# Two routed expert layers around top-k attention, with residual sums

A Trainium2 kernel in Tile, and a series of changes to it. Each change is traced through the code, then its result is given.

The eight blocks form two groups of four, and each group passes a routed expert layer, a top-32 attention and a second expert layer. `norm` writes normalized rows to DRAM and router logits to `r.lgs`; `route` turns them into 39 tiles of 128 slots, with a source row and a destination row per slot and an expert offset per tile. The main loop walks 4 stages of 39 tiles: an indirect load on the gpsimd queue, matmuls on the PE with weights picked by offset, Silu and copies on the scalar engine, products on the vector engine, and a scatter into `r.ys`. Norms, shared experts, routing and attention are Python generators; `Beside` emits them in queue order between the tile steps, against a budget of estimated microseconds. Tile slots and the dependencies between accesses of one tile order the engines under `tc.manual_schedule()`.

## The inputs

The reference program's inputs, by name, type and shape:

~~~text
L0_attn_x: float32 [8, 512, 128]
L0_attn_Wq: float32 [128, 128]
L0_attn_bq: float32 [128]
L0_attn_Wk: float32 [128, 128]
L0_attn_bk: float32 [128]
L0_attn_Wv: float32 [128, 128]
L0_attn_bv: float32 [128]
L0_attn_gamma: float32 [128]
L0_attn_beta: float32 [128]
L0_ffn_ln_gamma: float32 [128]
L0_ffn_ln_beta: float32 [128]
L0_ffn_router_w: float32 [8, 128]
L0_ffn_gate_up_w: float32 [8, 768, 128]
L0_ffn_down_w: float32 [8, 128, 384]
L0_ffn_shared_gate_up_w: float32 [256, 128]
L0_ffn_shared_down_w: float32 [128, 128]
~~~

## The kernel

This version passes the check below.

~~~python
from contextlib import ExitStack
import concourse.bass as bass
import concourse.tile as tile
from concourse import mybir
from concourse.masks import make_identity
from concourse._compat import with_exitstack
F32 = mybir.dt.float32
F16 = mybir.dt.float16
U32 = mybir.dt.uint32
I32 = mybir.dt.int32
AF = mybir.ActivationFunctionType
ALU = mybir.AluOpType
AX = mybir.AxisListType
P = 128
H = 128
NB = 8
W = 4
NE = 8
NF = 3
FF = NF * P
EW = 3 * FF
TOPK = 32
EPS = 1e-5
NEG_SLOPE = 0.01
TINY = 2.0**-126
TAKEN = -3.0e38
NG = 2
GB = NB // NG
GW = GB * W
GT = GW * P
NT = 2 * GT // P + NE - 1
NTP = (NT + 3) // 4 * 4
CH = 4
LAG = 4
LEAST = 1.5
HEAD = 1.0
AHEAD = 12
LAST = 5
BUDGET = (2.5, 4.2, 4.2, 2.5)
@with_exitstack
def kernel_body(
    ctx: ExitStack,
    tc: tile.TileContext,
    x: bass.AP,
    wqkvT: bass.AP,
    bqk: bass.AP,
    bv: bass.AP,
    attn_gamma: bass.AP,
    attn_beta: bass.AP,
    ffn_gb: bass.AP,
    router_wT: bass.AP,
    expert_w: bass.AP,
    sh_gate_upT: bass.AP,
    sh_downT: bass.AP,
    out: bass.AP,
):
    nc = tc.nc
    x_t = x.rearrange("b (w p) h -> b p w h", p=P)
    out_t = out.rearrange("b (w p) h -> b p w h", p=P)
    const = ctx.enter_context(tc.tile_pool(name="const", bufs=1))
    wts = ctx.enter_context(tc.tile_pool(name="wts", bufs=1))
    xpool = ctx.enter_context(tc.tile_pool(name="xpool", bufs=NB))
    grp = ctx.enter_context(tc.tile_pool(name="grp", bufs=2))
    one = ctx.enter_context(tc.tile_pool(name="one", bufs=1))
    front = ctx.enter_context(tc.tile_pool(name="front", bufs=GB))
    attn = ctx.enter_context(tc.tile_pool(name="attn", bufs=GB))
    work = ctx.enter_context(tc.tile_pool(name="work", bufs=2))
    small = ctx.enter_context(tc.tile_pool(name="small", bufs=2 * GB))
    hid = ctx.enter_context(tc.tile_pool(name="hid", bufs=3))
    gat = ctx.enter_context(tc.tile_pool(name="gat", bufs=4))
    ps_gu = ctx.enter_context(tc.tile_pool(name="ps_gu", bufs=3, space=bass.MemoryType.PSUM))
    ps_t = ctx.enter_context(tc.tile_pool(name="ps_t", bufs=1, space=bass.MemoryType.PSUM))
    ps_y = ctx.enter_context(tc.tile_pool(name="ps_y", bufs=1, space=bass.MemoryType.PSUM))
    ps_m = ctx.enter_context(tc.tile_pool(name="ps_m", bufs=3, space=bass.MemoryType.PSUM))
    dram = ctx.enter_context(tc.tile_pool(name="dram", bufs=1, space=bass.MemoryType.DRAM))
    xs = [xpool.tile([P, W, H], F32, tag="x", name=f"x_{b}") for b in range(NB)]
    for b in range(GB):
        nc.sync.dma_start(xs[b], x_t[b])
    gb = const.tile([P, 2], F32, tag="gb", name="gb")
    nc.sync.dma_start(gb, ffn_gb)
    rwT = const.tile([P, NE], F32, tag="rwT", name="rwT")
    nc.sync.dma_start(rwT, router_wT)
    gus = wts.tile([P, 2, P], F32, tag="gus", name="gu_sh")
    nc.sync.dma_start(gus, sh_gate_upT.rearrange("h (c f) -> h c f", f=P))
    dns = wts.tile([P, H], F32, tag="dns", name="dn_sh")
    nc.sync.dma_start(dns, sh_downT)
    for b in range(GB, NB):
        nc.sync.dma_start(xs[b], x_t[b])
    ew = wts.tile([P, NE * EW], F32, tag="ew", name="ew")
    for e in range(NE):
        nc.sync.dma_start(ew[:, e * EW : (e + 1) * EW], expert_w[e])
    wqkv = const.tile([P, 3, H], F32, tag="wqkv", name="wqkv")
    nc.sync.dma_start(wqkv, wqkvT.rearrange("t h o -> h t o"))
    bqk_sb = const.tile([P, 2], F32, tag="bqk", name="bqk_sb")
    nc.sync.dma_start(bqk_sb, bqk)
    bv_sb = const.tile([P, 1, H], F32, tag="bv", name="bv_sb")
    nc.sync.dma_start(bv_sb[:, 0, :], bv.to_broadcast([P, H]))
    ga_sb = const.tile([P, 1, H], F32, tag="ga", name="ga_sb")
    nc.sync.dma_start(ga_sb[:, 0, :], attn_gamma.to_broadcast([P, H]))
    be_sb = const.tile([P, 1, H], F32, tag="be", name="be_sb")
    nc.sync.dma_start(be_sb[:, 0, :], attn_beta.to_broadcast([P, H]))
    ident = const.tile([P, P], F32, tag="ident", name="ident")
    make_identity(nc, ident)
    mhalf = const.tile([P, GW], F32, tag="mhalf", name="mhalf")
    nc.gpsimd.memset(mhalf, -0.5)
    ones = const.tile([P, P], F32, tag="ones", name="ones")
    nc.gpsimd.memset(ones, 1.0)
    before = const.tile([P, P], F32, tag="before", name="before")
    nc.gpsimd.memset(before, 1.0)
    nc.gpsimd.affine_select(
        before, before, [[1, P]], ALU.is_gt, 0.0, base=0, channel_multiplier=-1
    )
    tri = const.tile([P, NE, NE], F32, tag="tri", name="tri")
    nc.gpsimd.memset(tri, 1.0)
    nc.gpsimd.affine_select(
        tri, tri, [[1, NE], [-1, NE]], ALU.is_ge, 0.0, base=0, channel_multiplier=0
    )
    zero = const.tile([1, H], F32, tag="zero", name="zero")
    nc.gpsimd.memset(zero, 0.0)
    def iota(name, shape, pattern, base=0, channel_multiplier=0, dtype=F32):
        t = const.tile(shape, dtype, tag=name, name=name)
        nc.gpsimd.iota(
            t, pattern, base=base, channel_multiplier=channel_multiplier,
            allow_small_or_imprecise_dtypes=True,
        )
        return t
    rev8 = iota("rev8", [P, 1, NE], [[0, 1], [-1, NE]], base=NE)
    lane = iota("lane", [P, 1, P], [[0, 1], [1, P]])
    tno = iota("tno", [P, 1, NTP], [[0, 1], [1, NTP]])
    fills = iota("fills", [P, 1, GW], [[0, 1], [P, GW]])
    toks = const.tile([P, 2, GW, 1], F16, tag="toks", name="toks")
    for k in range(2):
        sign = 1 - 2 * k
        nc.gpsimd.iota(
            toks[:, k], [[sign * P, GW], [0, 1]], base=sign, channel_multiplier=sign,
            allow_small_or_imprecise_dtypes=True,
        )
    spare = iota("spare", [P, NTP], [[P, NTP]], base=1 + 2 * GT, channel_multiplier=1)
    PAD = GW // 2
    csum = []
    for i in range(2):
        t = const.tile([P, PAD + GW, NE], F32, tag=f"cs{i}", name=f"csum_{i}")
        nc.gpsimd.memset(t[:, 0:PAD, :], 0.0)
        csum.append(t)
    def stats(src, name):
        st = small.tile([P, W, 6], F32, tag="st", name=f"st{name}")
        mv = small.tile([P, W, 2], F32, tag="mv", name=f"mv{name}")
        for w in range(W):
            nc.vector.bn_stats(st[:, w, :], src[:, w, :])
        for w in range(W):
            nc.vector.bn_aggr(mv[:, w, :], st[:, w, :])
        return mv
    def scales(mv, name, factor=1.0, eps=EPS):
        ve = small.tile([P, W], F32, tag="ve", name=f"ve{name}")
        nc.gpsimd.tensor_scalar(ve, mv[:, :, 1], factor, eps, ALU.mult, ALU.add)
        rstd = small.tile([P, W], F32, tag="rstd", name=f"rstd{name}")
        nc.gpsimd.tensor_tensor(rstd, ve, mhalf[:, 0:W], ALU.pow)
        return rstd
    def shifts(mv, rstd, name):
        nb = small.tile([P, W], F32, tag="nb", name=f"nb{name}")
        nc.vector.scalar_tensor_tensor(nb, mv[:, :, 0], -1.0, rstd, ALU.mult, ALU.mult)
        return nb
    def normalize(dst, src, mv, rstd):
        for w in range(W):
            nc.vector.tensor_scalar(
                dst[:, w, :], src[:, w, :], mv[:, w, 0:1], rstd[:, w : w + 1],
                ALU.subtract, ALU.mult,
            )
    def normalize_act(dst, src, rstd, nb):
        for w in range(W):
            nc.scalar.activation(
                dst[:, w, :], src[:, w, :], AF.Identity,
                bias=nb[:, w : w + 1], scale=rstd[:, w : w + 1],
            )
    def transposed(src, name, n=W):
        tp = ps_m.tile([P, W, P], F32, tag="m", name=name)
        for w in range(n):
            nc.tensor.transpose(tp[:, w, :], src[:, w, :], ident)
        return tp
    routed = {}
    class Routing:
        pass
    def begin(key, g):
        r = routed[key, g] = Routing()
        r.rows = dram.tile([1 + GT, H], F32, tag=f"n{key}{g}", name=f"rows_{key}_{g}")
        r.ys = dram.tile([1 + 2 * GT + NTP * P, H], F32, tag=f"y{key}{g}", name=f"ys_{key}_{g}")
        nc.sync.dma_start(r.rows[0:1, :], zero)
        r.lgs = grp.tile([P, GW, NE], F32, tag="lgs", name=f"lgs_{key}_{g}")
        r.nT, r.yg = {}, {}
    def norm(key, b):
        g, i = divmod(b, GB)
        r = routed[key, g]
        xb = xs[b]
        nm = f"_{key}_{b}"
        mv = stats(xb, nm)
        yield 1.3
        rstd = scales(mv, nm, 1.0 + EPS, EPS * EPS)
        yield 0.2
        nb = shifts(mv, rstd, nm)
        n = work.tile([P, W, H], F32, tag="n1", name=f"n1_{key}_{b}")
        normalize_act(n, xb, rstd, nb)
        rows_t = r.rows[1 : 1 + GT, :].rearrange("(b w p) h -> b p w h", p=P, w=W)
        nc.sync.dma_start(rows_t[i], n)
        yield 0.4
        tp = transposed(n, f"nTp_{key}_{b}")
        yield 0.2
        nT = r.nT[b] = front.tile([P, W, P], F32, tag="nT", name=f"nT_{key}_{b}")
        nc.scalar.activation(nT, tp, AF.Identity, bias=gb[:, 1:2], scale=gb[:, 0:1])
        yield 0.2
        lg = ps_m.tile([P, W, P], F32, tag="m", name=f"lg_{key}_{b}")
        for w in range(W):
            nc.tensor.matmul(lg[:, w, 0:NE], nT[:, w, :], rwT, start=True, stop=True)
        yield 0.4
        nc.vector.tensor_copy(r.lgs[:, i * W : (i + 1) * W, :], lg[:, :, 0:NE])
        yield 0.3
    def shared(key, b):
        g = b // GB
        xb, nT = xs[b], routed[key, g].nT[b]
        pg = ps_m.tile([P, W, P], F32, tag="m", name=f"pgs_{key}_{b}")
        nc.tensor.matmul(pg, gus[:, 0, :], nT, start=True, stop=True)
        yield 0.6
        s = work.tile([P, W, P], F32, tag="ss", name=f"ss_{key}_{b}")
        nc.scalar.activation(s, pg, AF.Silu)
        pu = ps_m.tile([P, W, P], F32, tag="m", name=f"pus_{key}_{b}")
        nc.tensor.matmul(pu, gus[:, 1, :], nT, start=True, stop=True)
        yield 0.6
        nc.vector.tensor_tensor(s, pu, s, ALU.mult)
        yield 0.7
        ysh = ps_m.tile([P, W, H], F32, tag="m", name=f"ysh_{key}_{b}")
        for w in range(W):
            nc.tensor.matmul(ysh[:, w, :], s[:, w, :], dns, start=True, stop=True)
        yield 0.6
        nc.vector.tensor_tensor(xb, ysh, xb, ALU.add)
        yield 0.7
    def route(key, g):
        r = routed[key, g]
        lgs = r.lgs
        full = [P, GW, NE]
        def big(tag):
            return one.tile(full, F32, tag=tag, name=f"{tag}_{key}_{g}")
        def col(tag):
            return one.tile([P, GW, 1], F32, tag=tag, name=f"{tag}_{key}_{g}")
        mx, sm, m0, m1, i0 = (col(t) for t in ("mx", "sm", "m0", "m1", "i0"))
        pr, eq, o0, o1 = (big(t) for t in ("pr", "eq", "o0", "o1"))
        nc.vector.tensor_reduce(mx[:, :, 0], lgs, AX.X, ALU.max)
        nc.vector.tensor_tensor(pr, lgs, mx.to_broadcast(full), ALU.subtract)
        nc.scalar.activation(pr, pr, AF.Exp)
        nc.vector.tensor_reduce(sm[:, :, 0], pr, AX.X, ALU.add)
        nc.vector.reciprocal(sm, sm)
        nc.vector.tensor_tensor(pr, pr, sm.to_broadcast(full), ALU.mult)
        nc.vector.scalar_tensor_tensor(pr, pr, TINY, pr, ALU.is_ge, ALU.mult)
        yield 0.9
        def first(o, m):
            nc.vector.tensor_reduce(m[:, :, 0], pr, AX.X, ALU.max)
            nc.vector.tensor_tensor(eq, pr, m.to_broadcast(full), ALU.is_equal)
            nc.vector.tensor_tensor(eq, eq, rev8.to_broadcast(full), ALU.mult)
            nc.vector.tensor_reduce(i0[:, :, 0], eq, AX.X, ALU.max)
            nc.vector.tensor_tensor(
                o, rev8.to_broadcast(full), i0.to_broadcast(full), ALU.is_equal
            )
        first(o0, m0)
        nc.vector.scalar_tensor_tensor(pr, o0, -4.0, pr, ALU.mult, ALU.add)
        yield 1.9
        first(o1, m1)
        yield 1.6
        a, c = csum
        own = big("own")
        nc.vector.tensor_tensor(own, o0, o1, ALU.add)
        nc.vector.tensor_copy(a[:, PAD:, :], own)
        step = 1
        while step < GW:
            nc.vector.tensor_tensor(
                c[:, PAD:, :], a[:, PAD:, :], a[:, PAD - step : PAD + GW - step, :], ALU.add
            )
            a, c = c, a
            step *= 2
        rank = ps_m.tile([P, W, P], F32, tag="m", name=f"rank_{key}_{g}")
        rank = rank.rearrange("p a b -> p (a b)")[:, 0 : (GW + 1) * NE]
        rank = rank.rearrange("p (w e) -> p w e", e=NE)
        nc.tensor.matmul(rank, ones, a[:, PAD - 1 :, :], start=True, stop=False)
        nc.tensor.matmul(rank[:, 0:GW, :], before, own, start=False, stop=True)
        yield 3.0
        cmp = one.tile([P, NE, GW], F32, tag="cmp", name=f"cmp_{key}_{g}")
        cnt = one.tile([P, NE, 1], F32, tag="cnt", name=f"cnt_{key}_{g}")
        nc.vector.tensor_copy(cnt[:, :, 0], rank[:, GW, :])
        nc.vector.tensor_tensor(
            cmp, cnt.to_broadcast([P, NE, GW]), fills.to_broadcast([P, NE, GW]), ALU.is_gt
        )
        tiles = one.tile([P, 1, NE], F32, tag="tiles", name=f"tiles_{key}_{g}")
        nc.vector.tensor_reduce(tiles[:, 0, :], cmp, AX.X, ALU.add)
        upto = one.tile([P, NE, NE], F32, tag="upto", name=f"upto_{key}_{g}")
        nc.vector.tensor_tensor(upto, tri, tiles.to_broadcast([P, NE, NE]), ALU.mult)
        end = one.tile([P, 1, NE], F32, tag="end", name=f"end_{key}_{g}")
        nc.vector.tensor_reduce(end[:, 0, :], upto, AX.X, ALU.add)
        base = one.tile([P, 1, NE], F32, tag="base", name=f"base_{key}_{g}")
        nc.vector.tensor_tensor(base, end, tiles, ALU.subtract)
        nc.vector.tensor_scalar(base, base, float(P), None, ALU.mult)
        yield 1.9
        at = big("at")
        nc.vector.tensor_tensor(at, rank[:, 0:GW, :], base.to_broadcast(full), ALU.add)
        posf = one.tile([P, 2, GW], F32, tag="posf", name=f"posf_{key}_{g}")
        for k, o in ((0, o0), (1, o1)):
            nc.vector.tensor_tensor(eq, o, at, ALU.mult)
            nc.vector.tensor_reduce(posf[:, k, :], eq, AX.X, ALU.add)
        pos = one.tile([P, 2 * GW, 1], U32, tag="pos", name=f"pos_{key}_{g}")
        nc.vector.tensor_copy(pos[:, :, 0], posf.rearrange("p k w -> p (k w)"))
        lo = one.tile([P, 2 * GW, 1], U32, tag="lo", name=f"lo_{key}_{g}")
        nc.vector.tensor_scalar(lo, pos, P - 1, None, ALU.bitwise_and)
        hi = one.tile([P, 2 * GW, 1], U32, tag="hi", name=f"hi_{key}_{g}")
        nc.vector.tensor_scalar(hi, pos, 7, None, ALU.logical_shift_right)
        yield 2.2
        hot = one.tile([P, 2 * GW, NTP], F16, tag="hot", name=f"hot_{key}_{g}")
        nc.vector.tensor_tensor(
            hot, tno.to_broadcast([P, 2 * GW, NTP]), hi.to_broadcast([P, 2 * GW, NTP]),
            ALU.is_equal,
        )
        for k in range(2):
            h = hot[:, k * GW : (k + 1) * GW, :]
            nc.vector.tensor_tensor(h, h, toks[:, k].to_broadcast([P, GW, NTP]), ALU.mult)
        yield 2.8
        inv = ps_m.tile([P, W, P], F32, tag="m", name=f"inv_{key}_{g}")
        inv = inv.rearrange("p a b -> p (a b)")[:, 0:NTP]
        part = 8
        for q in range(0, 2 * GW, part):
            lanes = work.tile([P, part, P], F16, tag="lanes", name=f"lanes_{key}_{g}_{q}")
            nc.vector.tensor_tensor(
                lanes, lane.to_broadcast([P, part, P]),
                lo[:, q : q + part, :].to_broadcast([P, part, P]), ALU.is_equal,
            )
            for j in range(part):
                i = q + j
                nc.tensor.matmul(
                    inv, lanes[:, j, :], hot[:, i, :], start=(i == 0), stop=(i == 2 * GW - 1)
                )
            yield 1.3
        r.src = grp.tile([P, NTP], U32, tag="src", name=f"src_{key}_{g}")
        signed = one.tile([P, NTP], F32, tag="signed", name=f"signed_{key}_{g}")
        nc.vector.tensor_copy(signed, inv)
        nc.vector.scalar_tensor_tensor(r.src, signed, -1.0, signed, ALU.mult, ALU.max)
        whose = one.tile([P, NTP, NE], F32, tag="whose", name=f"whose_{key}_{g}")
        nc.vector.tensor_tensor(
            whose, end.to_broadcast([P, NTP, NE]),
            tno.rearrange("p o t -> p t o").to_broadcast([P, NTP, NE]), ALU.is_le,
        )
        ex = one.tile([P, NTP], F32, tag="ex", name=f"ex_{key}_{g}")
        nc.vector.tensor_reduce(ex, whose, AX.X, ALU.add)
        r.off = grp.tile([P, NTP], I32, tag="off", name=f"off_{key}_{g}")
        nc.vector.tensor_scalar(r.off, ex, float(NE - 1), float(EW), ALU.min, ALU.mult)
        second = one.tile([P, NTP], F32, tag="second", name=f"second_{key}_{g}")
        nc.vector.tensor_scalar(second, signed, 0.0, float(GT), ALU.is_lt, ALU.mult)
        r.dst = grp.tile([P, NTP], U32, tag="dst", name=f"dst_{key}_{g}")
        nc.vector.tensor_tensor(second, second, r.src, ALU.add)
        nobody = one.tile([P, NTP], F32, tag="nobody", name=f"nobody_{key}_{g}")
        nc.vector.scalar_tensor_tensor(nobody, signed, 0.0, spare, ALU.is_equal, ALU.mult)
        nc.vector.tensor_tensor(r.dst, second, nobody, ALU.add)
        th = col("th")
        nc.vector.tensor_tensor(th, m0, m1, ALU.subtract)
        nc.scalar.activation(th, th, AF.Tanh, scale=0.5)
        r.gates = grp.tile([P, 2, GW], F32, tag="gates", name=f"gates_{key}_{g}")
        nc.vector.tensor_scalar(r.gates[:, 0, :], th[:, :, 0], 0.25, 0.25, ALU.mult, ALU.add)
        nc.vector.tensor_scalar(r.gates[:, 1, :], th[:, :, 0], -0.25, 0.25, ALU.mult, ALU.add)
        yield 1.3
    last_put = []
    apart = const.tile([1, 1], F32, tag="apart", name="apart")
    class Experts:
        def __init__(self, key, g):
            self.r, self.nm = routed[key, g], f"{key}_{g}"
            self.got, self.offs, self.hs, self.ps, self.ys = {}, {}, {}, {}, {}
            self.group = f"ys_{key}_{g}"
        def fetch(self, t):
            last_put.clear()
            c, j = divmod(t, CH)
            if j == 0:
                self.got[c] = gat.tile([P, CH, H], F32, tag="xg", name=f"xg_{self.nm}_{c}")
            nc.gpsimd.indirect_dma_start(
                self.got[c][:, j, :], None, self.r.rows,
                bass.IndirectOffsetOnAxis(ap=self.r.src[:, t : t + 1], axis=0),
            )
        def turn(self, c):
            n = min(CH, NT - c * CH)
            tp = transposed(self.got[c], f"xTp_{self.nm}_{c}", n)
            xT = gat.tile([P, CH, P], F32, tag="xT", name=f"xT_{self.nm}_{c}")
            nc.scalar.activation(
                xT[:, 0:n, :], tp[:, 0:n, :], AF.Identity, bias=gb[:, 1:2], scale=gb[:, 0:1]
            )
            _, vals = nc.values_load_multi_w_load_instructions(
                self.r.off[0:1, c * CH : c * CH + CH], engines=[mybir.EngineType.PE],
                min_val=0, max_val=(NE - 1) * EW,
                skip_runtime_bounds_check_because="clamped to the last expert's offset",
            )
            for j in range(n):
                self.offs[c * CH + j] = vals[j]
            self.got[c] = xT
        def up(self, t):
            xT = self.got[t // CH][:, t % CH, :]
            o = self.offs[t]
            pg = ps_gu.tile([P, FF], F32, tag="gu", name=f"pg_{self.nm}_{t}")
            nc.tensor.matmul(pg, xT, ew[:, bass.ds(o, FF)], start=True, stop=True)
            pu = ps_gu.tile([P, FF], F32, tag="gu", name=f"pu_{self.nm}_{t}")
            nc.tensor.matmul(pu, xT, ew[:, bass.ds(o + FF, FF)], start=True, stop=True)
            s = hid.tile([P, NF, P], F32, tag="s", name=f"s_{self.nm}_{t}")
            nc.scalar.activation(s.rearrange("p f t -> p (f t)"), pg, AF.Silu)
            self.hs[t], self.ps[t] = s, pu
        def mult(self, t):
            sf = self.hs[t].rearrange("p f t -> p (f t)")
            nc.vector.tensor_tensor(sf, self.ps.pop(t), sf, ALU.mult)
        def flip(self, t):
            s = self.hs[t]
            tp = ps_t.tile([P, NF, P], F32, tag="t", name=f"hTp_{self.nm}_{t}")
            for f in range(NF):
                nc.tensor.transpose(tp[:, f, :], s[:, f, :], ident)
            hT = hid.tile([P, NF, P], F32, tag="hT", name=f"hT_{self.nm}_{t}")
            nc.scalar.copy(hT, tp)
            self.hs[t] = hT
        def down(self, t):
            hT, o = self.hs.pop(t), self.offs[t]
            c, j = divmod(t, CH)
            if j == 0:
                self.ys[c] = ps_y.tile([P, CH, H], F32, tag="y", name=f"y_{self.nm}_{c}")
            for f in range(NF):
                nc.tensor.matmul(
                    self.ys[c][:, j, :], hT[:, f, :], ew[:, bass.ds(o + 2 * FF + f * H, H)],
                    start=(f == 0), stop=(f == NF - 1),
                )
        def bring(self, c):
            n = min(CH, NT - c * CH)
            yb = gat.tile([P, CH, H], F32, tag="yb", name=f"yb_{self.nm}_{c}")
            nc.scalar.copy(yb[:, 0:n, :], self.ys[c][:, 0:n, :])
            self.ys[c] = yb
        def put(self, t):
            c, j = divmod(t, CH)
            if last_put:
                nc.gpsimd.memset(apart, 0.0)
            last_put.append(t)
            put = nc.gpsimd.indirect_dma_start(
                self.r.ys, bass.IndirectOffsetOnAxis(ap=self.r.dst[:, t : t + 1], axis=0),
                self.ys[c][:, j, :], None,
            ).ins
            tc.declare_no_dep(put, group=self.group, reason="rows of other tokens")
            tc.add_to_no_dep_group(self.group, put)
    def load(key, b):
        g, i = divmod(b, GB)
        r = routed[key, g]
        yg = r.yg[b] = gat.tile([P, 2, W, H], F32, tag="yg", name=f"yg_{key}_{b}")
        ys_t = r.ys[1 : 1 + 2 * GT, :].rearrange("(k b w p) h -> b k p w h", k=2, p=P, w=W)
        for k in range(2):
            nc.sync.dma_start(yg[:, k], ys_t[i, k])
    def combine(key, b):
        g, i = divmod(b, GB)
        r = routed[key, g]
        xb = xs[b]
        yg = r.yg[b]
        for w in range(W):
            for k in range(2):
                q = i * W + w
                nc.vector.scalar_tensor_tensor(
                    xb[:, w, :], yg[:, k, w, :], r.gates[:, k, q : q + 1], xb[:, w, :],
                    ALU.mult, ALU.add,
                )
            if w % 2:
                yield 1.4
    def attention(b):
        xb = xs[b]
        h = attn.tile([P, W, H], F32, tag="h", name=f"ha_{b}")
        mv = stats(xb, f"_a_{b}")
        yield 1.3
        rstd = scales(mv, f"_a_{b}")
        yield 0.2
        normalize_act(h, xb, rstd, shifts(mv, rstd, f"_a_{b}"))
        nc.gpsimd.tensor_tensor(xb, xb, be_sb.to_broadcast([P, W, H]), ALU.add)
        yield 0.5
        tp = transposed(h, f"hTp_{b}")
        yield 0.3
        hT = attn.tile([P, W, P], F32, tag="a0", name=f"haT_{b}")
        nc.scalar.copy(hT, tp)
        yield 0.3
        qkT, pqk = [], []
        for i, s in enumerate("qk"):
            pq = ps_m.tile([P, W, P], F32, tag="m", name=f"p{s}_{b}")
            nc.tensor.matmul(pq, wqkv[:, i, :], hT, start=True, stop=True)
            yield 0.4
            t = attn.tile([P, W, P], F32, tag=f"a{i + 1}", name=f"{s}T_{b}")
            nc.scalar.activation(t, pq, AF.Identity, bias=bqk_sb[:, i : i + 1])
            qkT.append(t)
        pv = ps_m.tile([P, W, H], F32, tag="m", name=f"pv_{b}")
        for w in range(W):
            nc.tensor.matmul(pv[:, w, :], hT[:, w, :], wqkv[:, 2, :], start=True, stop=True)
        yield 0.4
        v = attn.tile([P, W, H], F32, tag="v", name=f"v_{b}")
        nc.vector.tensor_tensor(v, pv, bv_sb.to_broadcast([P, W, H]), ALU.add)
        psc = ps_m.tile([P, W, P], F32, tag="m", name=f"psc_{b}")
        for w in range(W):
            nc.tensor.matmul(psc[:, w, :], qkT[0][:, w, :], qkT[1][:, w, :], start=True, stop=True)
        yield 0.7
        sc = attn.tile([P, W, P], F32, tag="sc", name=f"sc_{b}")
        nc.scalar.activation(sc, psc, AF.Copy, scale=float(H) ** -0.5)
        yield 0.3
        tk = attn.tile([P, W, P], F32, tag="a0", name=f"tk_{b}")
        src = sc
        for r in range(TOPK // 8):
            m8 = small.tile([P, W, 8], F32, tag="am8", name=f"am8_{b}_{r}")
            for w in range(W):
                nc.vector.max(m8[:, w, :], src[:, w, :])
            if r == 0:
                nm = small.tile([P, W], F32, tag="nm", name=f"nm_{b}")
                nc.vector.tensor_scalar(nm, m8[:, :, 0], -1.0, None, ALU.mult)
            yield 0.9
            for w in range(W):
                nc.vector.match_replace(tk[:, w, :], m8[:, w, :], src[:, w, :], TAKEN)
            src = tk
            yield 1.1
            if r == 0:
                for w in range(W):
                    nc.scalar.activation(
                        sc[:, w, :], sc[:, w, :], AF.Exp, bias=nm[:, w : w + 1]
                    )
        nc.vector.scalar_tensor_tensor(sc, tk, TAKEN, sc, ALU.is_equal, ALU.mult)
        yield 0.7
        tp = transposed(sc, f"pTp_{b}")
        rs = small.tile([P, W, 1], F32, tag="rs", name=f"rs_{b}")
        nc.vector.tensor_reduce(rs[:, :, 0], sc, AX.X, ALU.add)
        nc.vector.reciprocal(rs, rs)
        yield 0.9
        pT = attn.tile([P, W, P], F32, tag="a1", name=f"pT_{b}")
        nc.scalar.copy(pT, tp)
        yield 0.3
        po = ps_m.tile([P, W, H], F32, tag="m", name=f"po_{b}")
        for w in range(W):
            nc.tensor.matmul(po[:, w, :], pT[:, w, :], v[:, w, :], start=True, stop=True)
        yield 0.4
        o = attn.tile([P, W, H], F32, tag="a2", name=f"o_{b}")
        for w in range(W):
            nc.scalar.activation(o[:, w, :], po[:, w, :], AF.Copy, scale=rs[:, w, :])
        yield 0.4
        nc.vector.scalar_tensor_tensor(o, o, NEG_SLOPE, o, ALU.mult, ALU.max)
        yield 0.7
        nc.gpsimd.tensor_tensor(o, o, h, ALU.add)
        yield 0.3
        mv = stats(o, f"_o_{b}")
        yield 1.3
        rstd = scales(mv, f"_o_{b}")
        yield 0.2
        normalize_act(o, o, rstd, shifts(mv, rstd, f"_o_{b}"))
        yield 0.4
        nc.gpsimd.tensor_tensor(o, o, ga_sb.to_broadcast([P, W, H]), ALU.mult)
        yield 0.3
        nc.vector.tensor_tensor(xb, xb, o, ALU.add)
        yield 0.7
    def chain(*gens):
        for g in gens:
            yield from g
    def together(gens, lag=0, least=0.0):
        live, n = dict(enumerate(gens)), 0
        while live:
            spent = 0.0
            for i in list(live):
                if n >= i * lag:
                    try:
                        cost = next(live[i])
                    except StopIteration:
                        del live[i]
                        continue
                    spent += cost
                    yield cost
            n += 1
            if live and spent < least:
                yield least - spent
    class Beside:
        def __init__(self):
            self.gens, self.credit = [], 0.0
        def add(self, gen):
            self.gens.append(gen)
        def step(self):
            while self.gens:
                try:
                    return next(self.gens[0])
                except StopIteration:
                    self.gens.pop(0)
            return None
        def spend(self, us):
            self.credit += us
            while self.credit > 0:
                cost = self.step()
                if cost is None:
                    self.credit = 0.0
                    return
                self.credit -= cost
        def drain(self, until=lambda: False):
            while not until() and self.step() is not None:
                pass
            self.credit = 0.0
    def blocks(g):
        return range(g * GB, (g + 1) * GB)
    beside = Beside()
    def attend(g):
        for b in blocks(g):
            load(0, b)
        begin(1, g)
        yield 2.0
        yield from together(
            (chain(combine(0, b), attention(b), norm(1, b)) for b in blocks(g)), LAG, LEAST
        )
        yield from route(1, g)
    def finish(g):
        for b in blocks(g):
            load(1, b)
        yield 2.0
        for b in blocks(g):
            yield from combine(1, b)
            nc.sync.dma_start(out_t[b], xs[b])
    def ready(gen, stage):
        yield from gen
        fetchable.add(stage)
    tc_guard = tc.manual_schedule()
    with tc_guard:
        for g in range(NG):
            begin(0, g)
        first = Beside()
        first.add(together(norm(0, b) for b in blocks(0)))
        first.drain()
        fetchable = set()
        nc.gpsimd.tensor_scalar(dns, dns, 0.5, None, ALU.mult)
        other = Beside()
        other.add(together((chain(shared(0, b), norm(0, b + GB)) for b in blocks(0)), 1))
        other.add(together((shared(0, b) for b in blocks(1)), 1))
        for _ in ready(route(0, 0), 0):
            other.spend(HEAD)
        stages = [(0, 0), (0, 1), (1, 0), (1, 1)]
        ex = []
        tiles = [(s, t) for s in range(len(stages)) for t in range(NT)]
        asked = 0
        def ask(n, upto):
            nonlocal asked
            while n and asked < min(upto, len(tiles)) and tiles[asked][0] in fetchable:
                s, t = tiles[asked]
                if s == len(ex):
                    ex.append(Experts(*stages[s]))
                ex[s].fetch(t)
                asked += 1
                n -= 1
        def chunk_of(i):
            s, t = tiles[i]
            return s, t // CH
        turned = set()
        def turn(i):
            if i < len(tiles) and chunk_of(i) not in turned:
                s, c = chunk_of(i)
                last = s * NT + min(NT, (c + 1) * CH)
                if last <= asked:
                    turned.add((s, c))
                    ex[s].turn(c)
        puts, brings = [], []
        def put(n):
            while n and puts:
                s, t = puts.pop(0)
                ex[s].put(t)
                n -= 1
        ask(AHEAD, AHEAD)
        beside.gens = other.gens
        beside.add(ready(route(0, 1), 1))
        for i in range(len(tiles) + 2):
            s, t = tiles[min(i, len(tiles) - 1)]
            if i < len(tiles):
                if t == NT - LAST and s + 1 < len(stages):
                    beside.drain(lambda: s + 1 in fetchable)
                ask(2, i + AHEAD)
                turn(i)
                ex[s].up(t)
            budget = BUDGET[s]
            for j in brings:
                ex[j[0]].bring(j[1])
            brings = []
            beside.spend(budget / 2)
            if i < len(tiles):
                ex[s].mult(t)
                turn(i + 2)
            if 1 <= i <= len(tiles):
                u, v = tiles[i - 1]
                ex[u].flip(v)
            put(1 if len(puts) <= CH else 2)
            beside.spend(budget / 2)
            if 2 <= i:
                u, v = tiles[i - 2]
                ex[u].down(v)
                if v % CH == CH - 1 or v == NT - 1:
                    c = v // CH
                    if v == NT - 1:
                        put(-1)
                        ex[u].bring(c)
                        for k in range(c * CH, NT):
                            ex[u].put(k)
                        if u == 0 or u == 1:
                            beside.add(ready(attend(u), u + 2))
                            beside.add(together((shared(1, b) for b in blocks(u)), 1))
                        if u == 2:
                            beside.add(finish(0))
                    else:
                        brings.append((u, c))
                        puts += [(u, k) for k in range(c * CH, (c + 1) * CH)]
        beside.drain()
        for _ in finish(1):
            pass
def kernel(**inputs):
    import numpy as np
    import concourse.bacc as bacc
    from concourse.bass_utils import run_bass_kernel_spmd
    a = {k: np.asarray(v) for k, v in inputs.items()}
    down = a["L0_ffn_down_w"].transpose(0, 2, 1).reshape(NE, NF, P, H).transpose(0, 2, 1, 3)
    arrays = {
        "x": a["L0_attn_x"],
        "wqkvT": np.stack([a["L0_attn_Wq"].T, a["L0_attn_Wk"].T, a["L0_attn_Wv"].T]),
        "bqk": np.stack([a["L0_attn_bq"], a["L0_attn_bk"]], axis=1),
        "bv": a["L0_attn_bv"][None],
        "attn_gamma": a["L0_attn_gamma"][None],
        "attn_beta": a["L0_attn_beta"][None],
        "ffn_gb": np.stack([a["L0_ffn_ln_gamma"], a["L0_ffn_ln_beta"]], axis=1),
        "router_wT": a["L0_ffn_router_w"].T,
        "expert_w": np.concatenate(
            [a["L0_ffn_gate_up_w"].transpose(0, 2, 1), down.reshape(NE, P, NF * H)], axis=2
        ),
        "sh_gate_upT": a["L0_ffn_shared_gate_up_w"].T,
        "sh_downT": a["L0_ffn_shared_down_w"].T,
    }
    arrays = {f"in_{k}": np.ascontiguousarray(v) for k, v in arrays.items()}
    nc = bacc.Bacc("TRN2", target_bir_lowering=False, num_devices=1)
    args = [
        nc.dram_tensor(k, v.shape, mybir.dt.from_np(v.dtype), kind="ExternalInput").ap()
        for k, v in arrays.items()
    ]
    out = nc.dram_tensor("out_x", a["L0_attn_x"].shape, F32, kind="ExternalOutput").ap()
    with tile.TileContext(nc) as tc:
        kernel_body(tc, *args, out)
    r = run_bass_kernel_spmd(nc, [arrays], core_ids=[0])
    return r.results[0]["out_x"]
~~~

## The check

Each version is built for the chip and then run in the instruction-level simulator with its race detector on. The run must end, and the outputs must be finite and agree with the reference within bounds. A version can fail by a data race (a PSUM bank conflict among them), a semaphore race, a deadlock, NaN or inf, wrong values, a read of memory that it has not written, or a refusal by the build. The simulator fills memory that was never written with NaN and refuses most reads of bytes that still belong to an earlier tile. Tile gives a tile its slot at its first write; tiles of one tag take their slots in the order in which the code first writes them, while other ready work may be reordered; a deadlock over slots is found when the kernel is built.

## Change 1, to the kernel above

~~~diff
--- before.py
+++ after.py
@@ -621,7 +621,8 @@
         fetchable = set()
         nc.gpsimd.tensor_scalar(dns, dns, 0.5, None, ALU.mult)
         other = Beside()
-        other.add(together((chain(shared(0, b), norm(0, b + GB)) for b in blocks(0)), 1))
+        other.add(together((chain(norm(0, b)) for b in blocks(1)), 1))
+        other.add(together((shared(0, b) for b in blocks(0)), 1))
         other.add(together((shared(0, b) for b in blocks(1)), 1))
         for _ in ready(route(0, 0), 0):
             other.spend(HEAD)
~~~

The change queues norm for the blocks of the second group ahead of shared for the blocks of the first, where the two had been chained per block. Two things are to be checked: whether each nT tile of the front pool can get one of its GB slots in the new order of first writes and reads, and whether r.lgs of the second group is complete before route(0, 1) reads it.

`front` has `bufs=GB`, four slots. `first.drain()` emits `norm(0, b)` for blocks 0 to 3, and each writes one `nT` tile, so all four slots are taken. Each tile is read by the `lg` matmuls of its norm and by the `pg` and `pu` matmuls of `shared(0, b)`; its slot is free only after the last of these.

`Beside.step` takes from `gens[0]` until it ends, and `gens[0]` is now `together((chain(norm(0, b)) for b in blocks(1)), 1)`. `nT_0_4` is thus written before any `shared(0, b)` is emitted, and it needs a slot that only such a `pu` matmul gives back. `pgs_0_0` has tag `m`, whose first writes follow code order; `lg_0_4` has that tag, stands earlier, and reads `nT_0_4`. So `nT_0_4` waits for `shared`, `shared` waits behind `lg_0_4`, and `lg_0_4` waits for `nT_0_4`.

The four norms fill columns 0 to 15 of `r.lgs`, and `beside.add(ready(route(0, 1), 1))` stands behind them, so that order is right. The circle over `nT` still stops the build.

Verdict: it deadlocks.

Result: the version deadlocked.

~~~text
DeadlockException: Deadlock detected!
Tile nT_0_4_471 (needed by I-472, InstActivation from kernel.py::208) is waiting for a slot of tag 'nT' of pool 'front' (bufs=4); all of that tag's slots are held by nT_0_0_298, nT_0_1_300, nT_0_2_302, nT_0_3_304.
If the tiles on a line above must be live at the same time, raise bufs= for their tag or give some of them another tag.
  line 732, in kernel: with tile.TileContext(nc) as tc:
~~~

## Change 2, to the kernel above

~~~diff
--- before.py
+++ after.py
@@ -691,8 +691,10 @@
                             ex[u].put(k)
                         if u == 0 or u == 1:
                             beside.add(ready(attend(u), u + 2))
-                            beside.add(together((shared(1, b) for b in blocks(u)), 1))
+                            if u == 1:
+                                beside.add(together((shared(1, b) for b in blocks(0)), 1))
                         if u == 2:
+                            beside.add(together((shared(1, b) for b in blocks(1)), 1))
                             beside.add(finish(0))
                     else:
                         brings.append((u, c))
~~~

The change queues shared(1, b) for the first group's blocks after attend(1), and for the second group's blocks just before finish(0). Two things are to be checked: whether every xs[b] has received its shared sum before finish stores it to out, and whether the nT tiles that norm(1, b) writes find free slots in front at their place in the queue.

`shared(1, b)` adds `ysh` into `xb`. The entry for blocks 0 to 3 is queued when `u == 1`, the entry for blocks 4 to 7 when `u == 2`, just ahead of `finish(0)`, and `finish(1)` runs after `beside.drain()`. `Beside.step` empties its queue front to back, so in code order every shared sum precedes the store to `out_t[b]`.

`front` gives `nT` four slots. `attend(0)` runs `norm(1, b)` for blocks 0 to 3 and fills all four. Their last readers are the `pg` and `pu` matmuls of `shared(1, b)`, which now stand behind `attend(1)`.

`attend(1)` itself runs `norm(1, b)` for blocks 4 to 7, so `nT_1_4` is a fifth tile and waits for a `pu` matmul of blocks 0 to 3. That matmul follows `pgs_1_0`, a tile of tag `m`. First writes of `m` follow code order, and `lg_1_4`, of the same tag, comes earlier and reads `nT_1_4`. Each waits for the next, and no slot of `nT` ever comes free.

Verdict: it deadlocks.

Result: the version deadlocked.

~~~text
DeadlockException: Deadlock detected!
Tile nT_1_4_5095 (needed by I-5096, InstActivation from kernel.py::208) is waiting for a slot of tag 'nT' of pool 'front' (bufs=4); all of that tag's slots are held by nT_1_0_3153, nT_1_1_3252, nT_1_2_3349, nT_1_3_3416.
If the tiles on a line above must be live at the same time, raise bufs= for their tag or give some of them another tag.
  line 733, in kernel: with tile.TileContext(nc) as tc:
~~~

## Change 3, to the kernel above

~~~diff
--- before.py
+++ after.py
@@ -258,15 +258,17 @@
             nc.vector.tensor_tensor(
                 o, rev8.to_broadcast(full), i0.to_broadcast(full), ALU.is_equal
             )
-        first(o0, m0)
+            yield 0.32
+        yield from first(o0, m0)
         nc.vector.scalar_tensor_tensor(pr, o0, -4.0, pr, ALU.mult, ALU.add)
-        yield 1.9
-        first(o1, m1)
-        yield 1.6
+        yield 0.32
+        yield from first(o1, m1)
         a, c = csum
         own = big("own")
         nc.vector.tensor_tensor(own, o0, o1, ALU.add)
+        yield 0.32
         nc.vector.tensor_copy(a[:, PAD:, :], own)
+        yield 0.32
         step = 1
         while step < GW:
             nc.vector.tensor_tensor(
~~~

The change makes first inside route a generator, called with yield from, and adds yields after the steps that select the experts and form own. Two things are to be checked: whether eq, i0, pr and the csum buffers stay untouched by other work emitted at the new yields, and whether both calls of first emit all their instructions before o0, o1, m0 and m1 are read.

`route(0, 0)` hands each yield to `other.spend(HEAD)`, which emits `shared` and `norm`; these use `ps_m`, `work`, `small`, `front`, `xs` and the second group's `r.lgs`. Later routes run as `gens[0]` of `beside`, beside the `Experts` steps, and the next route starts only when that generator ends. `eq`, `i0` and `pr` lie in pool `one` and `csum` in `const`, so they stay untouched.

Six spends of 1.0 now precede `rank`, which meets `ysh_0_0`, `pus_0_2` and `pgs_0_3` in the three `m` slots. The vector add that frees `ysh_0_0` needs nothing of `rank`. `ysh_0_1` then waits for the multiply on `pus_0_2`; the vector work ahead of it needs only the `rank` matmuls, which precede `ysh_0_1` on the PE. The slots turn over. A later route holds no `m` tile at any of the new yields.

`first` holds five vector instructions and then `yield 0.32`. `yield from first(o0, m0)` exhausts it before `nc.vector.scalar_tensor_tensor(pr, o0, -4.0` is emitted, and `yield from first(o1, m1)` before `own` is formed. `o0`, `o1`, `m0` and `m1` are complete ahead of every reader.

Verdict: it passes the check.

Result: the version passed the check.

## Change 4, to the kernel above

~~~diff
--- before.py
+++ after.py
@@ -314,19 +314,24 @@
             hot, tno.to_broadcast([P, 2 * GW, NTP]), hi.to_broadcast([P, 2 * GW, NTP]),
             ALU.is_equal,
         )
+        yield 1.5
         for k in range(2):
             h = hot[:, k * GW : (k + 1) * GW, :]
             nc.vector.tensor_tensor(h, h, toks[:, k].to_broadcast([P, GW, NTP]), ALU.mult)
-        yield 2.8
+            yield 0.8
         inv = ps_m.tile([P, W, P], F32, tag="m", name=f"inv_{key}_{g}")
         inv = inv.rearrange("p a b -> p (a b)")[:, 0:NTP]
-        part = 8
+        part, all_lanes = 8, []
         for q in range(0, 2 * GW, part):
-            lanes = work.tile([P, part, P], F16, tag="lanes", name=f"lanes_{key}_{g}_{q}")
+            lanes = gat.tile([P, part, P], F16, tag="lanes", name=f"lanes_{key}_{g}_{q}")
             nc.vector.tensor_tensor(
                 lanes, lane.to_broadcast([P, part, P]),
                 lo[:, q : q + part, :].to_broadcast([P, part, P]), ALU.is_equal,
             )
+            all_lanes.append(lanes)
+            yield 1.2
+        yield 1.0
+        for q, lanes in zip(range(0, 2 * GW, part), all_lanes):
             for j in range(part):
                 i = q + j
                 nc.tensor.matmul(
~~~

The change builds all lanes tiles first, in the gat pool instead of work, then issues the matmuls into inv in a second loop, with added yields. Two things are to be checked: whether gat has a slot for every lanes tile that is live before the first matmul reads one, and whether inv still accumulates each lanes and hot pair once under the right start and stop flags.

`range(0, 2 * GW, part)` is 0, 8, 16, 24, so a route builds four `lanes` tiles. `gat` has `bufs=4`, and a tag has its own slots apart from `xg`, `xT`, `yb` and `yg`. All four can therefore live before the first matmul. The next route begins after this generator ends, so its `lanes` writes wait only for matmuls already emitted.

In `route(0, 0)`, fourteen spends of 1.0 now precede the first `inv` matmul. By then only `ysh_0_3` of the first group's shared tiles is still to come; it is read before `nTp_0_4` appears, so `inv` shares the three `m` slots with one other tile at a time.

`zip` pairs each `q` with the tile built from `lo[:, q : q + part, :]`, and `i = q + j` runs 0 to 31 once. `start` holds at `i == 0` alone and `stop` at `i == 2 * GW - 1`. The tile behind `inv` is 512 fp32 per partition, one bank. By the Trainium skill's PSUM page a starting matmul clears bits only in its own bank, so work at the yields leaves the sum alone.

Verdict: it passes the check.

Result: the version passed the check.

## Change 5, on top of change 4

~~~diff
--- before.py
+++ after.py
@@ -33,7 +33,7 @@
 CH = 4
 LAG = 4
 LEAST = 1.5
-HEAD = 1.0
+HEAD = 0.3
 AHEAD = 12
 LAST = 5
 BUDGET = (2.5, 4.2, 4.2, 2.5)
@@ -84,21 +84,22 @@
     nc.sync.dma_start(gus, sh_gate_upT.rearrange("h (c f) -> h c f", f=P))
     dns = wts.tile([P, H], F32, tag="dns", name="dn_sh")
     nc.sync.dma_start(dns, sh_downT)
-    for b in range(GB, NB):
-        nc.sync.dma_start(xs[b], x_t[b])
     ew = wts.tile([P, NE * EW], F32, tag="ew", name="ew")
-    for e in range(NE):
-        nc.sync.dma_start(ew[:, e * EW : (e + 1) * EW], expert_w[e])
     wqkv = const.tile([P, 3, H], F32, tag="wqkv", name="wqkv")
-    nc.sync.dma_start(wqkv, wqkvT.rearrange("t h o -> h t o"))
     bqk_sb = const.tile([P, 2], F32, tag="bqk", name="bqk_sb")
-    nc.sync.dma_start(bqk_sb, bqk)
     bv_sb = const.tile([P, 1, H], F32, tag="bv", name="bv_sb")
-    nc.sync.dma_start(bv_sb[:, 0, :], bv.to_broadcast([P, H]))
     ga_sb = const.tile([P, 1, H], F32, tag="ga", name="ga_sb")
-    nc.sync.dma_start(ga_sb[:, 0, :], attn_gamma.to_broadcast([P, H]))
     be_sb = const.tile([P, 1, H], F32, tag="be", name="be_sb")
-    nc.sync.dma_start(be_sb[:, 0, :], attn_beta.to_broadcast([P, H]))
+    def load_rest():
+        for b in range(GB, NB):
+            nc.sync.dma_start(xs[b], x_t[b])
+        for e in range(NE):
+            nc.sync.dma_start(ew[:, e * EW : (e + 1) * EW], expert_w[e])
+        nc.sync.dma_start(wqkv, wqkvT.rearrange("t h o -> h t o"))
+        nc.sync.dma_start(bqk_sb, bqk)
+        nc.sync.dma_start(bv_sb[:, 0, :], bv.to_broadcast([P, H]))
+        nc.sync.dma_start(ga_sb[:, 0, :], attn_gamma.to_broadcast([P, H]))
+        nc.sync.dma_start(be_sb[:, 0, :], attn_beta.to_broadcast([P, H]))
     ident = const.tile([P, P], F32, tag="ident", name="ident")
     make_identity(nc, ident)
     mhalf = const.tile([P, GW], F32, tag="mhalf", name="mhalf")
@@ -272,17 +273,20 @@
             nc.vector.tensor_tensor(
                 c[:, PAD:, :], a[:, PAD:, :], a[:, PAD - step : PAD + GW - step, :], ALU.add
             )
+            yield 0.32
             a, c = c, a
             step *= 2
+        yield 1.0
         rank = ps_m.tile([P, W, P], F32, tag="m", name=f"rank_{key}_{g}")
         rank = rank.rearrange("p a b -> p (a b)")[:, 0 : (GW + 1) * NE]
         rank = rank.rearrange("p (w e) -> p w e", e=NE)
         nc.tensor.matmul(rank, ones, a[:, PAD - 1 :, :], start=True, stop=False)
         nc.tensor.matmul(rank[:, 0:GW, :], before, own, start=False, stop=True)
-        yield 3.0
+        yield 1.5
         cmp = one.tile([P, NE, GW], F32, tag="cmp", name=f"cmp_{key}_{g}")
         cnt = one.tile([P, NE, 1], F32, tag="cnt", name=f"cnt_{key}_{g}")
         nc.vector.tensor_copy(cnt[:, :, 0], rank[:, GW, :])
+        yield 0.2
         nc.vector.tensor_tensor(
             cmp, cnt.to_broadcast([P, NE, GW]), fills.to_broadcast([P, NE, GW]), ALU.is_gt
         )
~~~

The change moves the loads of the later xs blocks, ew, wqkv and the attention constants into a function load_rest, lowers HEAD, and adds and re-costs yields in route. Two things are to be checked: whether the csum buffers and own keep their values across the new yields until the rank matmuls read them, and whether load_rest's DMAs are issued before the first reads of their tiles.

After the memset that prepares `csum`, it and `own` are touched only by `route`; `other` emits `shared` and `norm` at the new yields, so the `rank` matmuls read them intact. `def load_rest():` is never called, so `xs[4]` is unwritten when `norm(0, 4)` reads it. That read stands later in the code than the point below.

`ps_m` has three `m` slots. Twenty spends of 0.3 precede the first `inv` matmul, with `ysh_0_0`, `pus_0_2` and `pgs_0_3` live. Spend 21 emits the add freeing `ysh_0_0`, and `inv` takes that slot. At spend 23 rounding in double precision leaves a credit of 2^-53, above zero, so `ysh_0_1` is emitted with 24 `inv` matmuls ahead and 8 behind.

`ysh_0_1` needs a slot. `nc.vector.tensor_copy(signed, inv)` frees `inv` after those 8, queued behind `ysh_0_1`. The multiply on `pus_0_2` stands behind that copy, and VectorE is a strict FIFO by the Trainium skill's PSUM page. `pgs_0_3` waits for `ss_0_3`; of two `ss` slots, `ss_0_1` is read by `ysh_0_1` itself.

Verdict: it deadlocks.

Result: the version deadlocked.

~~~text
DeadlockException: Deadlock detected!
Tile ysh_0_1_442 (needed by I-443, InstMatmult from kernel.py::232) is waiting for a slot of tag 'm' of pool 'ps_m' (bufs=3); all of that tag's slots are held by inv_0_0_402, pgs_0_3_415, pus_0_2_409.
If the tiles on a line above must be live at the same time, raise bufs= for their tag or give some of them another tag.
  line 740, in kernel: with tile.TileContext(nc) as tc:
~~~

## Change 6, to the kernel above

~~~diff
--- before.py
+++ after.py
@@ -342,24 +342,33 @@
             whose, end.to_broadcast([P, NTP, NE]),
             tno.rearrange("p o t -> p t o").to_broadcast([P, NTP, NE]), ALU.is_le,
         )
+        yield 0.5
         ex = one.tile([P, NTP], F32, tag="ex", name=f"ex_{key}_{g}")
         nc.vector.tensor_reduce(ex, whose, AX.X, ALU.add)
+        yield 0.5
         r.off = grp.tile([P, NTP], I32, tag="off", name=f"off_{key}_{g}")
         nc.vector.tensor_scalar(r.off, ex, float(NE - 1), float(EW), ALU.min, ALU.mult)
+        yield 0.32
         second = one.tile([P, NTP], F32, tag="second", name=f"second_{key}_{g}")
         nc.vector.tensor_scalar(second, signed, 0.0, float(GT), ALU.is_lt, ALU.mult)
+        yield 0.2
         r.dst = grp.tile([P, NTP], U32, tag="dst", name=f"dst_{key}_{g}")
         nc.vector.tensor_tensor(second, second, r.src, ALU.add)
+        yield 0.2
         nobody = one.tile([P, NTP], F32, tag="nobody", name=f"nobody_{key}_{g}")
         nc.vector.scalar_tensor_tensor(nobody, signed, 0.0, spare, ALU.is_equal, ALU.mult)
+        yield 0.2
         nc.vector.tensor_tensor(r.dst, second, nobody, ALU.add)
+        yield 0.2
         th = col("th")
         nc.vector.tensor_tensor(th, m0, m1, ALU.subtract)
+        yield 0.32
         nc.scalar.activation(th, th, AF.Tanh, scale=0.5)
         r.gates = grp.tile([P, 2, GW], F32, tag="gates", name=f"gates_{key}_{g}")
         nc.vector.tensor_scalar(r.gates[:, 0, :], th[:, :, 0], 0.25, 0.25, ALU.mult, ALU.add)
+        yield 0.32
         nc.vector.tensor_scalar(r.gates[:, 1, :], th[:, :, 0], -0.25, 0.25, ALU.mult, ALU.add)
-        yield 1.3
+        yield 0.32
     last_put = []
     apart = const.tile([1, 1], F32, tag="apart", name="apart")
     class Experts:
@@ -596,7 +605,7 @@
         for b in blocks(g):
             load(0, b)
         begin(1, g)
-        yield 2.0
+        yield 9.0
         yield from together(
             (chain(combine(0, b), attention(b), norm(1, b)) for b in blocks(g)), LAG, LEAST
         )
~~~

The change adds yields between the last steps of route and raises the cost of the first yield in attend from 2.0 to 9.0. Two things are to be checked: whether a stage enters fetchable only after r.src, r.off, r.dst and r.gates are written, and whether signed, second, m0, m1 and th, in single slots of one, keep their values across the new yields.

`ready` runs `yield from gen` and only then `fetchable.add(stage)`. The generator is `route(0, g)`, or `attend(g)`, whose last line is `yield from route(1, g)`. The new yields lie inside `route`, and `r.src`, `r.off`, `r.dst` and both halves of `r.gates` are emitted before its last `yield 0.32`. `ask` takes a tile only if `tiles[asked][0] in fetchable`, so `fetch`, `turn` and `put` come after them. The 9.0 only lowers the credit in `spend`; `beside.drain(lambda: s + 1 in fetchable)` at `t == NT - LAST` still brings the next stage in.

`signed`, `second`, `m0`, `m1` and `th` have one slot each in `one`. At these yields `route(0, 0)` lets in `shared` and `norm`, and the later routes let in `Experts` steps; neither takes a tile from `one`. Two routes never overlap, since `Beside.step` exhausts `gens[0]` first. `th` is subtracted, passed through `AF.Tanh` in place and read twice, ordered as accesses of one tile. `nc.vector.tensor_copy(signed, inv)` precedes the first new yield, so no `m` slot is held across them.

Verdict: it passes the check.

Result: the version passed the check.

## Change 7, to the kernel above

~~~diff
--- before.py
+++ after.py
@@ -429,9 +429,6 @@
             self.ys[c] = yb
         def put(self, t):
             c, j = divmod(t, CH)
-            if last_put:
-                nc.gpsimd.memset(apart, 0.0)
-            last_put.append(t)
             put = nc.gpsimd.indirect_dma_start(
                 self.r.ys, bass.IndirectOffsetOnAxis(ap=self.r.dst[:, t : t + 1], axis=0),
                 self.ys[c][:, j, :], None,
~~~

The change removes from put the memset of apart that separated consecutive scatters, together with the append to last_put. Two things are to be checked: whether scatters into r.ys that now follow one another directly on the gpsimd queue, declared free of dependencies on each other, complete without a data or semaphore race, and whether nothing else needs put to write apart or last_put.

The memset wrote `apart`, a `[1, 1]` tile of `const`. A scatter reads `r.dst` and `self.ys[c]` and writes `r.ys`, so the two share no bytes and the memset carried no wait for a scatter. Two scatters could thus be in flight together before the change as well, and `ask(AHEAD, AHEAD)` already issues twelve indirect DMAs one behind another on that queue. For a filled slot `r.src` is 1 to 2048, and `second` adds `GT` = 2048 where `signed` is negative; an empty slot gets `spare`, 4097 + 128t + p. Each slot of the 39 tiles thus names its own row.

The Trainium skill's DMA page says that nothing orders two DMAs on their own, and only the full completion count shows data landed. With disjoint rows the scatters need no mutual order, which is what `tc.declare_no_dep` states. Only `put` joins `self.group`; the DMAs of `load` stay outside it and wait for every scatter, and a `yb` slot still waits for its readers.

`apart` was written in `put` and read nowhere, so without a first write it takes no slot. `last_put` was read only by `if last_put:`, and `last_put.clear()` in `fetch` now clears an empty list. Nothing else rests on either.

Verdict: it passes the check.

Result: the version passed the check.
